# Cross-attention kernel in raw Bass: Pool start-up ordering, Pool copies rewritten as adds, stand-alone waits on three engines

A Trainium2 kernel in raw Bass, reviewed for correctness before it was run.

## The reference

~~~python
import numpy as np
import jax
import jax.numpy as jnp
def _softmax(x, axis=-1):
    return jax.nn.softmax(x, axis=axis)
def _gelu(x):
    return jax.nn.gelu(x, approximate=True)
def _silu(x):
    return jax.nn.silu(x)
def _sigmoid(x):
    return jax.nn.sigmoid(x)
def _layernorm(x, axis=-1, eps=1e-05):
    m = jnp.mean(x, axis=axis, keepdims=True)
    v = jnp.var(x, axis=axis, keepdims=True)
    return (x - m) / jnp.sqrt(v + eps)
def _scatter_add(tgt, idx, src, axis=0):
    return tgt.at[idx].add(src)
def _segment_sum(src, seg, n):
    return jax.ops.segment_sum(src, seg, n)
kernel_name = 'mk_xattn_seq_d1_seqx_r4_00811d'
def setup_inputs(seed: int=0):
    np.random.seed(seed)
    _w = jnp.asarray
    def _rec_inputs():
        import jax
        import jax.numpy as jnp
        _rk = jax.random.key(seed)
        x = 7.22e-05 + 1 * jax.random.normal(jax.random.fold_in(_rk, 1), (4, 512, 256), jnp.float32)
        _lenS = 512 - jax.random.randint(jax.random.fold_in(_rk, 7), (4,), 0, max(1, 512 // 4) + 1, jnp.int32)
        _lenS2 = 512 - jax.random.randint(jax.random.fold_in(_rk, 8), (4,), 0, max(1, 512 // 4) + 1, jnp.int32)
        _ctx_1024P = jax.random.normal(jax.random.fold_in(_rk, 11), (4, 16, 256), jnp.float32)
        _ctx_1024c = jax.random.dirichlet(jax.random.fold_in(_rk, 511), 0.3 * jnp.ones((16,), jnp.float32), (4, 512))
        _ctx_1024t = jnp.einsum('bsk,bkd->bsd', _ctx_1024c, _ctx_1024P)
        _ctx_1024t = _ctx_1024t * jax.lax.rsqrt(jnp.mean(jnp.square(_ctx_1024t)) + 1e-12) * 0.953939
        ctx_1024 = 4.13588e-05 + 0.999923 * (_ctx_1024t + 0.3 * jax.random.normal(jax.random.fold_in(_rk, 611), (4, 512, 256), jnp.float32))
        return (x, ctx_1024)
    x, ctx_1024 = _rec_inputs()
    def _L0_xattn_setup():
        import jax, jax.numpy as jnp
        import numpy as np
        H_S = 256
        N_HEADS = 16
        P_S = H_S // N_HEADS
        LN_EPS = 1e-05
        def layer_norm(x, gamma, beta):
            mu = jnp.mean(x, axis=-1, keepdims=True)
            var = jnp.var(x, axis=-1, keepdims=True)
            return (x - mu) * jax.lax.rsqrt(var + LN_EPS) * gamma + beta
        def _split_heads(x):
            b, s, _ = x.shape
            return x.reshape(b, s, N_HEADS, P_S).transpose(0, 2, 1, 3)
        key = jax.random.key(seed)
        ks = jax.random.split(key, 8)
        scale = 1.0 / np.sqrt(H_S)
        B, S = (4, 512)
        return {'q': jax.random.normal(ks[0], (B, S, H_S), jnp.float32), 'k': jax.random.normal(ks[1], (B, S, H_S), jnp.float32), 'v': jax.random.normal(ks[2], (B, S, H_S), jnp.float32), 'ln_q_g': jnp.ones((H_S,), jnp.float32), 'ln_q_b': jnp.zeros((H_S,), jnp.float32), 'ln_k_g': jnp.ones((H_S,), jnp.float32), 'ln_k_b': jnp.zeros((H_S,), jnp.float32), 'ln_v_g': jnp.ones((H_S,), jnp.float32), 'ln_v_b': jnp.zeros((H_S,), jnp.float32), 'w_q': jax.random.normal(ks[3], (H_S, H_S), jnp.float32) * scale, 'w_k': jax.random.normal(ks[4], (H_S, H_S), jnp.float32) * scale, 'w_v': jax.random.normal(ks[5], (H_S, H_S), jnp.float32) * scale, 'w_fc': jax.random.normal(ks[6], (H_S, H_S), jnp.float32) * scale, 'b_fc': jnp.zeros((H_S,), jnp.float32)}
    _L0_xattn_all = _L0_xattn_setup()
    _L0_xattn_in = {k: v for k, v in _L0_xattn_all.items() if k in ('ln_q_g', 'ln_q_b', 'ln_k_g', 'ln_k_b', 'ln_v_g', 'ln_v_b', 'w_q', 'w_k', 'w_v', 'w_fc', 'b_fc')}
    del _L0_xattn_all
    return {'x': x, 'ctx_1024': ctx_1024, 'L0_xattn_ln_q_g': _L0_xattn_in['ln_q_g'], 'L0_xattn_ln_q_b': _L0_xattn_in['ln_q_b'], 'L0_xattn_ln_k_g': _L0_xattn_in['ln_k_g'], 'L0_xattn_ln_k_b': _L0_xattn_in['ln_k_b'], 'L0_xattn_ln_v_g': _L0_xattn_in['ln_v_g'], 'L0_xattn_ln_v_b': _L0_xattn_in['ln_v_b'], 'L0_xattn_w_q': _L0_xattn_in['w_q'], 'L0_xattn_w_k': _L0_xattn_in['w_k'], 'L0_xattn_w_v': _L0_xattn_in['w_v'], 'L0_xattn_w_fc': _L0_xattn_in['w_fc'], 'L0_xattn_b_fc': _L0_xattn_in['b_fc']}
def reference(x, ctx_1024, L0_xattn_ln_q_g, L0_xattn_ln_q_b, L0_xattn_ln_k_g, L0_xattn_ln_k_b, L0_xattn_ln_v_g, L0_xattn_ln_v_b, L0_xattn_w_q, L0_xattn_w_k, L0_xattn_w_v, L0_xattn_w_fc, L0_xattn_b_fc):
    import jax
    import jax.numpy as jnp
    def _L0_xattn_ref(q, k, v, ln_q_g, ln_q_b, ln_k_g, ln_k_b, ln_v_g, ln_v_b, w_q, w_k, w_v, w_fc, b_fc):
        import jax, jax.numpy as jnp
        import numpy as np
        H_S = 256
        N_HEADS = 16
        P_S = H_S // N_HEADS
        LN_EPS = 1e-05
        def layer_norm(x, gamma, beta):
            mu = jnp.mean(x, axis=-1, keepdims=True)
            var = jnp.var(x, axis=-1, keepdims=True)
            return (x - mu) * jax.lax.rsqrt(var + LN_EPS) * gamma + beta
        def _split_heads(x):
            b, s, _ = x.shape
            return x.reshape(b, s, N_HEADS, P_S).transpose(0, 2, 1, 3)
        b, q_l, _ = q.shape
        qh = _split_heads(layer_norm(q, ln_q_g, ln_q_b) @ w_q.T)
        kh = _split_heads(layer_norm(k, ln_k_g, ln_k_b) @ w_k.T)
        vh = _split_heads(layer_norm(v, ln_v_g, ln_v_b) @ w_v.T)
        scores = jnp.einsum('bhqp,bhkp->bhqk', qh, kh) / jnp.sqrt(jnp.float32(P_S))
        attn = jax.nn.softmax(scores, axis=-1)
        ctx = jnp.einsum('bhqk,bhkp->bhqp', attn, vh)
        ctx = ctx.transpose(0, 2, 1, 3).reshape(b, q_l, H_S)
        out = ctx @ w_fc.T + b_fc
        return q + out
    x = _L0_xattn_ref(x, ctx_1024, ctx_1024, L0_xattn_ln_q_g, L0_xattn_ln_q_b, L0_xattn_ln_k_g, L0_xattn_ln_k_b, L0_xattn_ln_v_g, L0_xattn_ln_v_b, L0_xattn_w_q, L0_xattn_w_k, L0_xattn_w_v, L0_xattn_w_fc, L0_xattn_b_fc)
    return x
_drawn_inputs = setup_inputs
def setup_inputs(seed=0):
    import zlib
    import numpy as np
    out = dict(_drawn_inputs(seed))
    spreads = {'L0_xattn_ln_q_g': (1.0, 0.2),
     'L0_xattn_ln_q_b': (0.0, 0.525),
     'L0_xattn_ln_k_g': (1.0, 0.2),
     'L0_xattn_ln_k_b': (0.0, 0.8),
     'L0_xattn_ln_v_g': (1.0, 0.2),
     'L0_xattn_ln_v_b': (0.0, 0.1),
     'L0_xattn_b_fc': (0.0, 0.1)}
    factors = {}
    for name, (base, spread) in spreads.items():
        noise = np.random.default_rng([zlib.crc32(name.encode()), seed]).standard_normal(out[name].shape)
        drawn = base * np.exp(spread * noise) if base else spread * noise
        out[name] = jnp.asarray(drawn.astype(out[name].dtype))
    for name, factor in factors.items():
        out[name] = (out[name] * factor).astype(out[name].dtype)
    return out
~~~

## The kernel before

This version failed with a data race:

~~~text
RaceCondition: Serialization hazard (Pool instruction with Q7 core 0 writing SBUF partitions 96-111 then Pool instruction with Q7 core 6 writing SBUF partitions 96-111): the earlier instruction is Pool instruction #5 and engine Pool is only synchronized with Pool instructions through #4 when the current instruction issues; two Q7 cores both reading, or both writing, the same 16 SBUF partitions at the same time can corrupt data and hang the Pool engine (seen on trn2 hardware). Make the Pool engine wait for the earlier instruction's completion before it issues the current one.
Earlier instruction:
I-544 :  PL Memset out=[dt.bfloat16@ks_set+786432:[[8192, 32], [1, 8192]]] mode=Const constant=16256  update:S[s_ones]++1
Current instruction:
I-545 :  PL Memset out=[dt.float32@v_st_set+16:[[2048, 128], [32, 64], [1, 16]]] mode=Const constant=1065353216  update:S[s_vones]++1
~~~

~~~python
from contextlib import ExitStack
import concourse.bass as bass
from concourse import mybir
F32 = mybir.dt.float32
BF16 = mybir.dt.bfloat16
ALU = mybir.AluOpType
ACT = mybir.ActivationFunctionType
AX = mybir.AxisListType
P = 128
B, S, DM = 4, 512, 256
HEADS, HD = 16, 16
G = 4
UNITS = HEADS // G
T = S // P
FT = DM // P
ROWS = 6 * HD
MROWS = 3
TILES = T * G
LEAD = 24
EPS = 1e-5
SCALE = float(HD) ** -0.5
QPARTS = ((0, 0, 3), (3, 1, 2), (5, 2, 1))
DMA = 16
def build(nc, x, ctx_in, wq, wk, wv, wfc, ln_cols, b_fc, eye, out):
    with ExitStack() as stack:
        def sb(name, shape, dt=F32):
            return stack.enter_context(nc.sbuf_tensor(name, shape, dt))
        def sem(name):
            return stack.enter_context(nc.semaphore(name))
        q_rows = nc.dram_tensor("q_rows", (B, 2, 6, HD, HEADS // 2, S), BF16, kind="Internal").ap()
        k_rows = nc.dram_tensor("k_rows", (B, 2, 6, HD, HEADS // 2, S), BF16, kind="Internal").ap()
        unit_out = nc.dram_tensor("unit_out", (B, UNITS, G, 32, S), F32, kind="Internal").ap()
        recip_rows = nc.dram_tensor("recip_rows", (B, HEADS, S), F32, kind="Internal").ap()
        ident = sb("ident", [P, P])
        ident_b = sb("ident_b", [P, P], BF16)
        w_sb = {n: sb("w_" + n, [P, FT, DM]) for n in ("q", "k", "v", "fc")}
        lnc = sb("lnc", [P, 6, FT])
        bias = sb("bias", [P, DM])
        eps = sb("eps", [P, 1])
        xin = sb("xin", [P, B * T, DM])
        cin = sb("cin", [P, B * T, DM])
        xn = sb("xn", [P, 2, T, DM])
        stats = sb("stats", [P, 2 * T, 6])
        mv = sb("mv", [P, 2 * T, 2])
        std = sb("std", [P, 2 * T])
        newton = sb("newton", [P, 4, 2 * T])
        rstd = sb("rstd", [P, 2 * T])
        lnT = sb("lnT", [P, 3, FT, S])
        parts = sb("parts", [P, 4, 3, S], BF16)
        rest = sb("rest", [P, 2, S])
        v_all = sb("v_all", [P, B * T, DM])
        qs = sb("qs", [P, UNITS, G, S], BF16)
        ks = sb("ks", [P, UNITS, G, S], BF16)
        neg_max = sb("neg_max", [P, 4, G, T])
        m_rest = sb("m_rest", [P, 2, G * T])
        m_parts = sb("m_parts", [P, 2, MROWS, G * T], BF16)
        m_rows = sb("m_rows", [MROWS * G * T, 2, P], BF16)
        v_st = sb("v_st", [P, UNITS, T, G, 32])
        probs = sb("probs", [P, 4, G, S])
        o_sb = sb("o_sb", [P, 2, S])
        heads_out = cin[:, :, :].rearrange("p a b -> p (a b)").rearrange("p (h t) -> p h t", h=2)
        sums = sb("sums", [P, B, S // 8])
        recips = sb("recips", [P, B, S // 8])
        r_all = sb("r_all", [P, 2, B * S])
        ctxT = sb("ctxT", [P, 2, 2, S])
        ps = stack.enter_context(nc.psum_tensor("ps", [P, 8, S], F32))
        trn = [ps[:, k] for k in range(4)]
        prj = [ps[:, 4 + k] for k in range(2)]
        vps = [ps[:, 6 + k] for k in range(2)]
        st_ps = [ps[:, k] for k in range(2)]
        mx_ps = [ps[:, 2 + 2 * k:4 + 2 * k] for k in range(2)]
        pv_ps = ps[:, 6]
        mt_ps = ps[:, 7, 0:P // 2].bitcast(BF16)
        s_lx, s_lc, s_cst, s_w = sem("s_lx"), sem("s_lc"), sem("s_cst"), sem("s_w")
        s_ib, s_eps = sem("s_ib"), sem("s_eps")
        s_bs, s_mv, s_sd, s_nw, s_xn = sem("s_bs"), sem("s_mv"), sem("s_sd"), sem("s_nw"), sem("s_xn")
        s_tr, s_tev, s_prj, s_vprj, s_vev = sem("s_tr"), sem("s_tev"), sem("s_prj"), sem("s_vprj"), sem("s_vev")
        s_p1, s_rest, s_p2, s_p3, s_xr = sem("s_p1"), sem("s_rest"), sem("s_p2"), sem("s_p3"), sem("s_xr")
        s_pw = [sem(f"s_pw{k}") for k in range(4)]
        s_load = [sem(f"s_load{g}") for g in range(UNITS)]
        s_mrow = [sem(f"s_mrow{g}") for g in range(UNITS)]
        s_ones, s_vones = sem("s_ones"), sem("s_vones")
        s_mx, s_red, s_mstep, s_mp, s_mt, s_mtev = (sem("s_mx"), sem("s_red"), sem("s_mstep"), sem("s_mp"),
                                                    sem("s_mt"), sem("s_mtev"))
        s_st, s_exp, s_vst, s_pv, s_oev = sem("s_st"), sem("s_exp"), sem("s_vst"), sem("s_pv"), sem("s_oev")
        s_ow = [sem(f"s_ow{k}") for k in range(2)]
        s_ds, s_rc, s_rw, s_rr = sem("s_ds"), sem("s_rc"), sem("s_rw"), sem("s_rr")
        s_ct, s_fc, s_fin, s_out = sem("s_ct"), sem("s_fc"), sem("s_fin"), sem("s_out")
        x_t = x.rearrange("b (t p) d -> b p t d", p=P)
        c_t = ctx_in.rearrange("b (t p) d -> b p t d", p=P)
        out_t = out.rearrange("b (t p) d -> b p t d", p=P)
        block = stack.enter_context(nc.Block())
        @block.sync
        def _(sp):
            def load_inputs(b):
                sp.dma_start(xin[:, bass.ts(b, T)], x_t[b]).then_inc(s_lx, DMA)
                sp.dma_start(cin[:, bass.ts(b, T)], c_t[b]).then_inc(s_lc, DMA)
            def write_parts(b):
                for k in range(4):
                    sp.wait_ge(s_p3, 4 * b + k + 1)
                    if k < 2:
                        for row, part, n in QPARTS:
                            dst = q_rows[b, k % 2, row:row + n].rearrange("c d h t -> (d h) c t")
                            src = parts[:, k, part, :].unsqueeze(1).to_broadcast([P, n, S])
                            sp.dma_start(dst, src).then_inc(s_pw[k], DMA)
                    else:
                        for row, n in ((0, 3), (3, 2), (5, 1)):
                            dst = k_rows[b, k % 2, row:row + n].rearrange("c d h t -> (d h) c t")
                            sp.dma_start(dst, parts[:, k, 0:n, :]).then_inc(s_pw[k], DMA)
            def load_stacks(b, g):
                sp.wait_ge(s_pw[g // 2], 3 * DMA * (b + 1))
                sp.wait_ge(s_pw[2 + g // 2], 3 * DMA * (b + 1))
                for rows, dst in ((q_rows, qs), (k_rows, ks)):
                    sp.dma_start(dst[0:ROWS, g], rows[b, g // 2, :, :, bass.ts(g % 2, G)].rearrange("c d h t -> (c d) h t"))\
                      .then_inc(s_load[g], DMA)
            def write_max_rows(w, slot, par):
                sp.wait_ge(s_mtev, w + 1)
                sp.dma_start(qs[ROWS:ROWS + MROWS, slot], m_rows[:, par, :]).then_inc(s_mrow[slot], DMA)
            def store_unit(b, g):
                u = UNITS * b + g
                sp.wait_ge(s_oev, u + 1)
                sp.dma_start(unit_out[b, g].rearrange("j r t -> (j r) t"), o_sb[:, g % 2, :])\
                  .then_inc(s_ow[g % 2], DMA)
                sp.wait_ge(s_ow[g % 2], DMA * (2 * b + g // 2 + 1))
                sp.wait_ge(s_ds, 2 * DMA * u)
                rows = 64 * (g % 2)
                sp.dma_start(heads_out[rows:rows + 64, g // 2, bass.ts(b, S)], unit_out[b, g, :, 0:HD, :])\
                  .then_inc(s_ds, DMA)
                sp.dma_start(sums[32 * g:32 * g + 32, b, :],
                             unit_out[b, g, :, HD, :].rearrange("j (c w) -> j c w", c=8)).then_inc(s_ds, DMA)
            def spread_recips(b):
                sp.wait_ge(s_rc, b + 1)
                sp.dma_start(recip_rows[b].rearrange("h (c w) -> (h c) w", c=8), recips[:, b, :])\
                  .then_inc(s_rw, DMA)
                sp.wait_ge(s_rw, DMA * (b + 1))
                for half in range(2):
                    src = recip_rows[b, bass.ts(half, HEADS // 2), :].unsqueeze(1)\
                        .to_broadcast([HEADS // 2, HD, S])
                    sp.dma_start(r_all[:, half, bass.ts(b, S)], src).then_inc(s_rr, DMA)
            def batch(b, first=False, last=False):
                for g in range(UNITS):
                    if g and not last:
                        sp.wait_ge(s_st, TILES * (UNITS * b + g))
                        load_stacks(b + 1, g - 1)
                    if g:
                        store_unit(b, g - 1)
                    if not (last and g == UNITS - 1):
                        write_max_rows(UNITS * b + g + 1, (g + 1) % UNITS, (g + 1) % 2)
                if not first:
                    spread_recips(b - 1)
                if not last:
                    sp.wait_ge(s_st, TILES * UNITS * (b + 1))
                    load_stacks(b + 1, UNITS - 1)
                store_unit(b, UNITS - 1)
            load_inputs(0)
            sp.dma_start(ident[:, :], eye).then_inc(s_cst, DMA)
            sp.dma_start(lnc[:, :, :], ln_cols).then_inc(s_cst, DMA)
            for n, w in (("q", wq), ("k", wk), ("v", wv), ("fc", wfc)):
                sp.dma_start(w_sb[n][:, :, :], w.rearrange("(f p) n -> p f n", p=P)).then_inc(s_w, DMA)
            sp.dma_start(bias[:, :], b_fc.partition_broadcast(P)).then_inc(s_w, DMA)
            with sp.Fori(0, B - 1) as i:
                sp.wait_ge(s_lx, DMA * (i + 1))
                sp.wait_ge(s_lc, DMA * (i + 1))
                load_inputs(i + 1)
                write_parts(i)
            for g in range(UNITS):
                load_stacks(0, g)
            write_parts(B - 1)
            write_max_rows(0, 0, 0)
            batch(0, first=True)
            with sp.Fori(1, B - 1) as b:
                batch(b)
            batch(B - 1, last=True)
            spread_recips(B - 1)
            with sp.Fori(0, B) as b:
                for h in range(2):
                    sp.wait_ge(s_fin, 2 * b + h + 1)
                    sp.dma_start(out_t[b][:, bass.ts(h, 2)], xin[:, bass.ds(b * T + 2 * h, 2)])\
                      .then_inc(s_out, DMA)
            sp.wait_ge(s_out, DMA * 2 * B)
        @block.gpsimd
        def _(pool):
            nc.gpsimd.memset(ks[ROWS:P, :, :, :], 1.0).then_inc(s_ones, 1)
            nc.gpsimd.memset(v_st[:, :, :, :, HD:32], 1.0).then_inc(s_vones, 1)
            pool.wait_ge(s_w, 5 * DMA)
            with pool.Fori(0, B) as i:
                pool.wait_ge(s_xn, 2 * i + 1)
                nc.gpsimd.tensor_tensor(xin[:, bass.ts(i, T)], xin[:, bass.ts(i, T)],
                                        bias[:, :].unsqueeze(1).to_broadcast([P, T, DM]), ALU.add)\
                  .then_inc(s_xr, 1)
                for k in range(4):
                    pool.wait_ge(s_p2, 4 * i + k + 1)
                    nc.gpsimd.tensor_tensor(parts[:, k, 2, :], rest[:, k % 2, :], parts[:, k, 1, :],
                                            ALU.subtract).then_inc(s_p3, 1)
            pool.wait_ge(s_vev, 2 * B)
            def unit(b, g, first):
                w = UNITS * b + g
                if not first:
                    pool.wait_ge(s_pv, T * (w - UNITS + 1))
                nc.gpsimd.tensor_copy(
                    v_st[:, g, :, :, 0:HD],
                    v_all[:, bass.ts(b, T), G * HD * g:G * HD * (g + 1)].rearrange("p t (j d) -> p t j d", j=G))\
                    .then_inc(s_vst, 1)
                pool.wait_ge(s_red, 2 * T * (w + 1))
                if not (first and g < 2):
                    pool.wait_ge(s_mt, w - 1)
                src = neg_max[:, g, :, :].rearrange("p j t -> p (j t)")
                mp, mr = m_parts[:, g % 2], m_rest[:, :, :]
                nc.gpsimd.tensor_copy(mp[:, 0, :], src).then_inc(s_mstep, 1)
                pool.wait_ge(s_mstep, 4 * w + 1)
                nc.gpsimd.tensor_tensor(mr[:, 0, :], src, mp[:, 0, :], ALU.subtract).then_inc(s_mstep, 1)
                pool.wait_ge(s_mstep, 4 * w + 2)
                nc.gpsimd.tensor_copy(mp[:, 1, :], mr[:, 0, :]).then_inc(s_mstep, 1)
                pool.wait_ge(s_mstep, 4 * w + 3)
                nc.gpsimd.tensor_tensor(mp[:, 2, :], mr[:, 0, :], mp[:, 1, :], ALU.subtract).then_inc(s_mstep, 1)
                pool.wait_ge(s_mstep, 4 * w + 4)
                pool.sem_inc(s_mp, 1)
            for g in range(UNITS):
                unit(0, g, True)
            with pool.Fori(1, B) as b:
                for g in range(UNITS):
                    unit(b, g, False)
            with pool.Fori(0, B // 2) as i:
                for par in range(2):
                    b = 2 * i + par
                    pool.wait_ge(s_rr, 2 * DMA * (b + 1))
                    pool.wait_ge(s_ds, 2 * DMA * UNITS * (b + 1))
                    pool.wait_ge(s_fc, 4 * i)
                    for half in range(2):
                        nc.gpsimd.tensor_tensor(ctxT[:, par, half, :], heads_out[:, half, bass.ts(b, S)],
                                                r_all[:, half, bass.ts(b, S)], ALU.mult).then_inc(s_ct, 1)
        @block.scalar
        def _(act):
            def sqrt_var(b):
                act.wait_ge(s_mv, 2 * b + 2)
                nc.scalar.activation(std[:, :], mv[:, :, 1], ACT.Sqrt, bias=eps[:, 0:1]).then_inc(s_sd, 1)
            def transposed_inputs(b):
                for n in range(3):
                    for f in range(FT):
                        k = FT * min(n, 1) + f
                        act.wait_ge(s_tr, 4 * b + k + 1)
                        if f == 0:
                            if n < 2:
                                act.wait_ge(s_prj, 4 * b)
                            else:
                                act.wait_ge(s_vprj, 2 * b)
                        nc.scalar.activation(lnT[:, n, f, :], trn[k], ACT.Identity,
                                             scale=lnc[:, 2 * n, f:f + 1], bias=lnc[:, 2 * n + 1, f:f + 1])\
                          .then_inc(s_tev, 1)
            def first_parts(b):
                for k in range(4):
                    act.wait_ge(s_prj, 4 * b + k + 1)
                    act.wait_ge(s_pw[k], 3 * DMA * b)
                    nc.scalar.activation(parts[:, k, 0, :], prj[k % 2], ACT.Identity).then_inc(s_p1, 1)
            def values(b):
                for k in range(2):
                    act.wait_ge(s_vprj, 2 * b + k + 1)
                    nc.scalar.activation(v_all[:, bass.ds(b * T + 2 * k, 2)],
                                         vps[k].rearrange("p (t n) -> p t n", t=2), ACT.Identity)\
                      .then_inc(s_vev, 1)
            act.wait_ge(s_eps, 1)
            sqrt_var(0)
            act.wait_ge(s_cst, 2 * DMA)
            with act.Fori(0, B - 1) as i:
                transposed_inputs(i)
                sqrt_var(i + 1)
                first_parts(i)
                values(i)
            transposed_inputs(B - 1)
            first_parts(B - 1)
            values(B - 1)
            def max_rows(b, slot, par):
                act.wait_ge(s_mt, UNITS * b + slot + 1)
                nc.scalar.activation(m_rows[:, par, :], mt_ps[0:MROWS * G * T, :], ACT.Identity)\
                  .then_inc(s_mtev, 1)
            def unit_output(b, g):
                u = UNITS * b + g
                act.wait_ge(s_pv, T * (u + 1))
                act.wait_ge(s_ow[g % 2], DMA * (2 * b + g // 2))
                nc.scalar.activation(o_sb[:, g % 2, :], pv_ps, ACT.Identity).then_inc(s_oev, 1)
            def batch(b, last):
                for g in range(UNITS):
                    for s in range(TILES):
                        q, m = T * g + s // G, TILES * g + s
                        act.wait_ge(s_st, TILES * UNITS * b + m + 1)
                        if s % G == 0:
                            act.wait_ge(s_pv, T * UNITS * b + max(q - 3, 0))
                        nc.scalar.activation(probs[:, q % 4, s % G, :], st_ps[m % 2], ACT.Exp, scale=SCALE)\
                          .then_inc(s_exp, 1)
                        if s == 6 and g:
                            unit_output(b, g - 1)
                        if s == 13 and not (last and g == UNITS - 1):
                            if g:
                                act.wait_ge(s_mrow[g - 1], DMA * (b + 1))
                            else:
                                act.wait_ge(s_mrow[UNITS - 1], DMA * b)
                            max_rows(b, g + 1, (g + 1) % 2)
                unit_output(b, UNITS - 1)
            max_rows(0, 0, 0)
            with act.Fori(0, B - 1) as b:
                batch(b, False)
            batch(B - 1, True)
        @block.vector
        def _(dve):
            def layer_norm(b):
                for n, src, landed in ((0, xin, s_lx), (1, cin, s_lc)):
                    dve.wait_ge(landed, DMA * (b + 1))
                    for t in range(T):
                        last = nc.vector.bn_stats(stats[:, n * T + t, :], src[:, bass.ds(b * T + t, 1)].rearrange("p a d -> p (a d)"))
                    last.then_inc(s_bs, 1)
                    dve.wait_ge(s_bs, 2 * b + n + 1)
                    for t in range(T):
                        last = nc.vector.bn_aggr(mv[:, n * T + t, :], stats[:, n * T + t, :])
                    last.then_inc(s_mv, 1)
                dve.wait_ge(s_sd, b + 1)
                y, y2, vy2, corr = (newton[:, k, :] for k in range(4))
                nc.vector.reciprocal(y, std[:, :]).then_inc(s_nw, 1)
                dve.wait_ge(s_nw, 5 * b + 1)
                nc.vector.tensor_tensor(y2, y, y, ALU.mult).then_inc(s_nw, 1)
                dve.wait_ge(s_nw, 5 * b + 2)
                nc.vector.scalar_tensor_tensor(out=vy2, in0=mv[:, :, 1], scalar=EPS, in1=y2,
                                               op0=ALU.add, op1=ALU.mult).then_inc(s_nw, 1)
                dve.wait_ge(s_nw, 5 * b + 3)
                nc.vector.tensor_scalar(corr, vy2, -0.5, 1.5, ALU.mult, ALU.add).then_inc(s_nw, 1)
                dve.wait_ge(s_nw, 5 * b + 4)
                nc.vector.tensor_tensor(rstd[:, :], y, corr, ALU.mult).then_inc(s_nw, 1)
                dve.wait_ge(s_nw, 5 * b + 5)
                dve.wait_ge(s_tr, 4 * b)
                for n, src in ((0, xin), (1, cin)):
                    for t in range(T):
                        k = n * T + t
                        last = nc.vector.tensor_scalar(xn[:, n, t, :], src[:, bass.ds(b * T + t, 1)].rearrange("p a d -> p (a d)"), mv[:, k, 0:1],
                                                       rstd[:, k:k + 1], ALU.subtract, ALU.mult)
                    last.then_inc(s_xn, 1)
            def second_parts(b):
                for k in range(4):
                    dve.wait_ge(s_p1, 4 * b + k + 1)
                    dve.wait_ge(s_p3, 4 * b + max(k - 1, 0))
                    nc.vector.tensor_tensor(rest[:, k % 2, :], prj[k % 2], parts[:, k, 0, :], ALU.subtract)\
                      .then_inc(s_rest, 1)
                    dve.wait_ge(s_rest, 4 * b + k + 1)
                    nc.vector.tensor_copy(parts[:, k, 1, :], rest[:, k % 2, :]).then_inc(s_p2, 1)
            nc.vector.memset(eps[:, :], EPS).then_inc(s_eps, 1)
            layer_norm(0)
            dve.wait_ge(s_cst, 2 * DMA)
            nc.vector.tensor_copy(ident_b[:, :], ident[:, :]).then_inc(s_ib, 1)
            with dve.Fori(0, B - 1) as i:
                layer_norm(i + 1)
                second_parts(i)
            second_parts(B - 1)
            def unit_max(b, g, first):
                w = UNITS * b + g
                if not first:
                    dve.wait_ge(s_mp, w - UNITS + 1)
                for t in range(T):
                    for h in range(2):
                        dve.wait_ge(s_mx, 2 * T * w + 2 * t + h + 1)
                        nc.vector.tensor_reduce(neg_max[:, g, 2 * h:2 * h + 2, t], mx_ps[h], AX.X, ALU.max,
                                                negate=True).then_inc(s_red, 1)
            def recip(b):
                dve.wait_ge(s_ds, 2 * DMA * UNITS * (b + 1))
                nc.vector.reciprocal(recips[:, b, :], sums[:, b, :]).then_inc(s_rc, 1)
            for g in range(UNITS):
                unit_max(0, g, True)
            with dve.Fori(1, B) as b:
                for g in range(UNITS):
                    unit_max(b, g, False)
                    if g == 2:
                        recip(b - 1)
            recip(B - 1)
            with dve.Fori(0, B // 2) as i:
                for par in range(2):
                    for h in range(2):
                        k = 2 * par + h
                        dve.wait_ge(s_fc, 4 * i + k + 1)
                        dve.wait_ge(s_xr, B)
                        dst = xin[:, bass.ds(i * 2 * T + 2 * k, 2)]
                        nc.vector.tensor_tensor(dst, ps[:, k, :].rearrange("p (t n) -> p t n", t=2), dst, ALU.add)\
                          .then_inc(s_fin, 1)
        @block.tensor
        def _(pe):
            pe.wait_ge(s_cst, 2 * DMA)
            pe.wait_ge(s_w, 5 * DMA)
            with pe.Fori(0, B) as i:
                pe.wait_ge(s_tev, 6 * i)
                for n in range(2):
                    pe.wait_ge(s_xn, 2 * i + n + 1)
                    for f in range(FT):
                        for t in range(T):
                            last = nc.tensor.transpose(trn[FT * n + f][:, bass.ts(t, P)],
                                                       xn[:, n, t, bass.ts(f, P)], ident[:, :])
                        last.then_inc(s_tr, 1)
                for k in range(4):
                    n, half = k // 2, k % 2
                    pe.wait_ge(s_tev, 6 * i + 2 * n + 2)
                    pe.wait_ge(s_rest, 4 * i + max(k - 1, 0))
                    for f in range(FT):
                        last = nc.tensor.matmul(prj[half], w_sb["qk"[n]][:, f, bass.ts(half, P)], lnT[:, n, f, :],
                                                start=(f == 0), stop=(f == FT - 1))
                    last.then_inc(s_prj, 1)
                pe.wait_ge(s_tev, 6 * i + 6)
                pe.wait_ge(s_vev, 2 * i)
                for t in range(T):
                    for f in range(FT):
                        last = nc.tensor.matmul(vps[t // 2][:, bass.ts(t % 2, DM)], lnT[:, 2, f, bass.ts(t, P)],
                                                w_sb["v"][:, f, :], start=(f == 0), stop=(f == FT - 1))
                    if t % 2:
                        last.then_inc(s_vprj, 1)
            def max_tile(b, n):
                g, t, j = n // TILES, n % TILES // G, n % G
                b, g = b + g // UNITS, g % UNITS
                if n % TILES == 0:
                    pe.wait_ge(s_load[g], 2 * DMA * (b + 1))
                if j % 2 == 0 and not (isinstance(b, int) and b == 0 and n < 4):
                    pe.wait_ge(s_red, (TILES * UNITS * b + n % (TILES * UNITS)) // 2 - 1 if isinstance(b, int)
                               else TILES * UNITS // 2 * b + n % (TILES * UNITS) // 2 - 1)
                r = nc.tensor.matmul(mx_ps[j // 2][:, j % 2, :], qs[0:ROWS, g, j, bass.ts(t, P)], ks[0:ROWS, g, j, :],
                                     start=True, stop=True)
                if j % 2:
                    r.then_inc(s_mx, 1)
            def max_transpose(b, slot, par):
                w = UNITS * b + slot
                pe.wait_ge(s_mp, w + 1)
                pe.wait_ge(s_mtev, w)
                nc.tensor.transpose(mt_ps[0:MROWS * G * T, :], m_parts[:, par].rearrange("p c n -> p (c n)"),
                                    ident_b[:, :]).then_inc(s_mt, 1)
            def score_tile(b, m):
                g, t, j = m // TILES, m % TILES // G, m % G
                if m % TILES == 0:
                    pe.wait_ge(s_mrow[g], DMA * (b + 1))
                if m > 1:
                    pe.wait_ge(s_exp, TILES * UNITS * b + m - 1)
                elif m == 0:
                    pe.wait_ge(s_exp, TILES * UNITS * b)
                nc.tensor.matmul(st_ps[m % 2], ks[0:ROWS + MROWS, g, j, bass.ts(t, P)], qs[0:ROWS + MROWS, g, j, :],
                                 start=True, stop=True).then_inc(s_st, 1)
            def values_product(b, q):
                g, t = q // T, q % T
                u = UNITS * b + g
                if t == 0:
                    pe.wait_ge(s_vst, u + 1)
                    pe.wait_ge(s_oev, u)
                pe.wait_ge(s_exp, TILES * UNITS * b + G * (q + 1))
                for j in range(G):
                    last = nc.tensor.matmul(pv_ps[32 * j:32 * j + 32, :], v_st[:, g, t, j, :], probs[:, q % 4, j, :],
                                            start=(t == 0), stop=(t == T - 1))
                last.then_inc(s_pv, 1)
            def batch(b, last):
                for q in range(T * UNITS):
                    for m in range(G * q, G * q + G):
                        if not last or m + LEAD < TILES * UNITS:
                            max_tile(b, m + LEAD)
                        score_tile(b, m)
                    if q:
                        values_product(b, q - 1)
                    if q % T == T - 2 and not (last and q > T * UNITS - T):
                        max_transpose(b, q // T + 1, (q // T + 1) % 2)
                values_product(b, T * UNITS - 1)
            pe.wait_ge(s_rest, 4 * B)
            pe.wait_ge(s_vev, 2 * B)
            pe.wait_ge(s_ones, 1)
            pe.wait_ge(s_vones, 1)
            pe.wait_ge(s_ib, 1)
            for n in range(LEAD):
                max_tile(0, n)
            max_transpose(0, 0, 0)
            with pe.Fori(0, B - 1) as b:
                batch(b, False)
            batch(B - 1, True)
            pe.wait_ge(s_oev, B * UNITS)
            with pe.Fori(0, B // 2) as i:
                for par in range(2):
                    pe.wait_ge(s_ct, 4 * i + 2 * par + 2)
                    if par == 0:
                        pe.wait_ge(s_fin, 4 * i)
                    for t in range(T):
                        for half in range(2):
                            last = nc.tensor.matmul(ps[:, 2 * par + t // 2, bass.ts(t % 2, DM)],
                                                    ctxT[:, par, half, bass.ts(t, P)], w_sb["fc"][:, half, :],
                                                    start=(half == 0), stop=(half == 1))
                        if t % 2:
                            last.then_inc(s_fc, 1)
def kernel(x, ctx_1024, L0_xattn_ln_q_g, L0_xattn_ln_q_b, L0_xattn_ln_k_g, L0_xattn_ln_k_b, L0_xattn_ln_v_g,
           L0_xattn_ln_v_b, L0_xattn_w_q, L0_xattn_w_k, L0_xattn_w_v, L0_xattn_w_fc, L0_xattn_b_fc):
    import numpy as np
    import concourse.bacc as bacc
    from concourse.bass_utils import run_bass_kernel_spmd
    def by_dimension(w):
        return np.ascontiguousarray(np.asarray(w).T.reshape(DM, 2, HEADS // 2, HD).transpose(0, 1, 3, 2)
                                    .reshape(DM, DM))
    vectors = (L0_xattn_ln_q_g, L0_xattn_ln_q_b, L0_xattn_ln_k_g, L0_xattn_ln_k_b, L0_xattn_ln_v_g, L0_xattn_ln_v_b)
    arrays = {
        "x": np.asarray(x),
        "context": np.asarray(ctx_1024),
        "wqT": by_dimension(L0_xattn_w_q),
        "wkT": by_dimension(L0_xattn_w_k),
        "wvT": np.ascontiguousarray(np.asarray(L0_xattn_w_v).T),
        "wfcT": np.ascontiguousarray(np.asarray(L0_xattn_w_fc).T),
        "ln_cols": np.ascontiguousarray(np.stack([np.asarray(v).reshape(FT, P) for v in vectors]).transpose(2, 0, 1)),
        "b_fc": np.asarray(L0_xattn_b_fc),
        "eye": np.eye(P, dtype=np.float32),
    }
    nc = bacc.Bacc("TRN2", target_bir_lowering=False, num_devices=1)
    args = [nc.dram_tensor(n, a.shape, mybir.dt.from_np(a.dtype), kind="ExternalInput").ap()
            for n, a in arrays.items()]
    out = nc.dram_tensor("out", (B, S, DM), F32, kind="ExternalOutput").ap()
    build(nc, *args, out)
    result = run_bass_kernel_spmd(nc, [arrays], core_ids=[0])
    return result.results[0]["out"]
~~~

## The change

The change orders the two Pool fills whose Q7 cores overlapped on partitions 96-111, by making Pool wait for the first fill before issuing the second. Pool's copies and fp32-to-bf16 conversions become additions with a tile of zeros, so the steady-state Pool work is `tensor_tensor` on all 128 partitions. A helper, `wait_alone`, follows selected waits on the sync, vector and tensor engines with an increment of a private semaphore, so that each wait stands as its own instruction. The spread of the softmax reciprocals now also waits for the previous batch's `s_rr` transfers before issuing new ones.

~~~diff
--- before.py
+++ after.py
@@ -55,8 +55,9 @@
         m_rest = sb("m_rest", [P, 2, G * T])
         m_parts = sb("m_parts", [P, 2, MROWS, G * T], BF16)
         m_rows = sb("m_rows", [MROWS * G * T, 2, P], BF16)
         v_st = sb("v_st", [P, UNITS, T, G, 32])
+        zeros = sb("zeros", [P, T * G * HD])
         probs = sb("probs", [P, 4, G, S])
         o_sb = sb("o_sb", [P, 2, S])
         heads_out = cin[:, :, :].rearrange("p a b -> p (a b)").rearrange("p (h t) -> p h t", h=2)
         sums = sb("sums", [P, B, S // 8])
@@ -88,17 +89,22 @@
         s_ct, s_fc, s_fin, s_out = sem("s_ct"), sem("s_fc"), sem("s_fin"), sem("s_out")
         x_t = x.rearrange("b (t p) d -> b p t d", p=P)
         c_t = ctx_in.rearrange("b (t p) d -> b p t d", p=P)
         out_t = out.rearrange("b (t p) d -> b p t d", p=P)
+        s_zero = sem("s_zero")
+        s_own = {e: sem("s_own_" + e) for e in ("sp", "dve", "pe")}
+        def wait_alone(eng, name, semaphore, value):
+            eng.wait_ge(semaphore, value)
+            eng.sem_inc(s_own[name], 1)
         block = stack.enter_context(nc.Block())
         @block.sync
         def _(sp):
             def load_inputs(b):
                 sp.dma_start(xin[:, bass.ts(b, T)], x_t[b]).then_inc(s_lx, DMA)
                 sp.dma_start(cin[:, bass.ts(b, T)], c_t[b]).then_inc(s_lc, DMA)
             def write_parts(b):
                 for k in range(4):
-                    sp.wait_ge(s_p3, 4 * b + k + 1)
+                    wait_alone(sp, "sp", s_p3, 4 * b + k + 1)
                     if k < 2:
                         for row, part, n in QPARTS:
                             dst = q_rows[b, k % 2, row:row + n].rearrange("c d h t -> (d h) c t")
                             src = parts[:, k, part, :].unsqueeze(1).to_broadcast([P, n, S])
@@ -107,50 +113,51 @@
                         for row, n in ((0, 3), (3, 2), (5, 1)):
                             dst = k_rows[b, k % 2, row:row + n].rearrange("c d h t -> (d h) c t")
                             sp.dma_start(dst, parts[:, k, 0:n, :]).then_inc(s_pw[k], DMA)
             def load_stacks(b, g):
-                sp.wait_ge(s_pw[g // 2], 3 * DMA * (b + 1))
-                sp.wait_ge(s_pw[2 + g // 2], 3 * DMA * (b + 1))
+                wait_alone(sp, "sp", s_pw[g // 2], 3 * DMA * (b + 1))
+                wait_alone(sp, "sp", s_pw[2 + g // 2], 3 * DMA * (b + 1))
                 for rows, dst in ((q_rows, qs), (k_rows, ks)):
                     sp.dma_start(dst[0:ROWS, g], rows[b, g // 2, :, :, bass.ts(g % 2, G)].rearrange("c d h t -> (c d) h t"))\
                       .then_inc(s_load[g], DMA)
             def write_max_rows(w, slot, par):
-                sp.wait_ge(s_mtev, w + 1)
+                wait_alone(sp, "sp", s_mtev, w + 1)
                 sp.dma_start(qs[ROWS:ROWS + MROWS, slot], m_rows[:, par, :]).then_inc(s_mrow[slot], DMA)
             def store_unit(b, g):
                 u = UNITS * b + g
-                sp.wait_ge(s_oev, u + 1)
+                wait_alone(sp, "sp", s_oev, u + 1)
                 sp.dma_start(unit_out[b, g].rearrange("j r t -> (j r) t"), o_sb[:, g % 2, :])\
                   .then_inc(s_ow[g % 2], DMA)
-                sp.wait_ge(s_ow[g % 2], DMA * (2 * b + g // 2 + 1))
-                sp.wait_ge(s_ds, 2 * DMA * u)
+                wait_alone(sp, "sp", s_ow[g % 2], DMA * (2 * b + g // 2 + 1))
+                wait_alone(sp, "sp", s_ds, 2 * DMA * u)
                 rows = 64 * (g % 2)
                 sp.dma_start(heads_out[rows:rows + 64, g // 2, bass.ts(b, S)], unit_out[b, g, :, 0:HD, :])\
                   .then_inc(s_ds, DMA)
                 sp.dma_start(sums[32 * g:32 * g + 32, b, :],
                              unit_out[b, g, :, HD, :].rearrange("j (c w) -> j c w", c=8)).then_inc(s_ds, DMA)
             def spread_recips(b):
-                sp.wait_ge(s_rc, b + 1)
+                wait_alone(sp, "sp", s_rc, b + 1)
                 sp.dma_start(recip_rows[b].rearrange("h (c w) -> (h c) w", c=8), recips[:, b, :])\
                   .then_inc(s_rw, DMA)
-                sp.wait_ge(s_rw, DMA * (b + 1))
+                wait_alone(sp, "sp", s_rw, DMA * (b + 1))
+                wait_alone(sp, "sp", s_rr, 2 * DMA * b)
                 for half in range(2):
                     src = recip_rows[b, bass.ts(half, HEADS // 2), :].unsqueeze(1)\
                         .to_broadcast([HEADS // 2, HD, S])
                     sp.dma_start(r_all[:, half, bass.ts(b, S)], src).then_inc(s_rr, DMA)
             def batch(b, first=False, last=False):
                 for g in range(UNITS):
                     if g and not last:
-                        sp.wait_ge(s_st, TILES * (UNITS * b + g))
+                        wait_alone(sp, "sp", s_st, TILES * (UNITS * b + g))
                         load_stacks(b + 1, g - 1)
                     if g:
                         store_unit(b, g - 1)
                     if not (last and g == UNITS - 1):
                         write_max_rows(UNITS * b + g + 1, (g + 1) % UNITS, (g + 1) % 2)
                 if not first:
                     spread_recips(b - 1)
                 if not last:
-                    sp.wait_ge(s_st, TILES * UNITS * (b + 1))
+                    wait_alone(sp, "sp", s_st, TILES * UNITS * (b + 1))
                     load_stacks(b + 1, UNITS - 1)
                 store_unit(b, UNITS - 1)
             load_inputs(0)
             sp.dma_start(ident[:, :], eye).then_inc(s_cst, DMA)
@@ -158,10 +165,10 @@
             for n, w in (("q", wq), ("k", wk), ("v", wv), ("fc", wfc)):
                 sp.dma_start(w_sb[n][:, :, :], w.rearrange("(f p) n -> p f n", p=P)).then_inc(s_w, DMA)
             sp.dma_start(bias[:, :], b_fc.partition_broadcast(P)).then_inc(s_w, DMA)
             with sp.Fori(0, B - 1) as i:
-                sp.wait_ge(s_lx, DMA * (i + 1))
-                sp.wait_ge(s_lc, DMA * (i + 1))
+                wait_alone(sp, "sp", s_lx, DMA * (i + 1))
+                wait_alone(sp, "sp", s_lc, DMA * (i + 1))
                 load_inputs(i + 1)
                 write_parts(i)
             for g in range(UNITS):
                 load_stacks(0, g)
@@ -173,16 +180,19 @@
             batch(B - 1, last=True)
             spread_recips(B - 1)
             with sp.Fori(0, B) as b:
                 for h in range(2):
-                    sp.wait_ge(s_fin, 2 * b + h + 1)
+                    wait_alone(sp, "sp", s_fin, 2 * b + h + 1)
                     sp.dma_start(out_t[b][:, bass.ts(h, 2)], xin[:, bass.ds(b * T + 2 * h, 2)])\
                       .then_inc(s_out, DMA)
-            sp.wait_ge(s_out, DMA * 2 * B)
+            wait_alone(sp, "sp", s_out, DMA * 2 * B)
         @block.gpsimd
         def _(pool):
             nc.gpsimd.memset(ks[ROWS:P, :, :, :], 1.0).then_inc(s_ones, 1)
+            pool.wait_ge(s_ones, 1)
             nc.gpsimd.memset(v_st[:, :, :, :, HD:32], 1.0).then_inc(s_vones, 1)
+            nc.gpsimd.memset(zeros[:, :], 0.0).then_inc(s_zero, 1)
+            pool.wait_ge(s_zero, 1)
             pool.wait_ge(s_w, 5 * DMA)
             with pool.Fori(0, B) as i:
                 pool.wait_ge(s_xn, 2 * i + 1)
                 nc.gpsimd.tensor_tensor(xin[:, bass.ts(i, T)], xin[:, bass.ts(i, T)],
@@ -196,22 +206,22 @@
             def unit(b, g, first):
                 w = UNITS * b + g
                 if not first:
                     pool.wait_ge(s_pv, T * (w - UNITS + 1))
-                nc.gpsimd.tensor_copy(
+                nc.gpsimd.tensor_tensor(
                     v_st[:, g, :, :, 0:HD],
-                    v_all[:, bass.ts(b, T), G * HD * g:G * HD * (g + 1)].rearrange("p t (j d) -> p t j d", j=G))\
-                    .then_inc(s_vst, 1)
+                    v_all[:, bass.ts(b, T), G * HD * g:G * HD * (g + 1)].rearrange("p t (j d) -> p t j d", j=G),
+                    zeros[:, :].rearrange("p (t j d) -> p t j d", t=T, j=G), ALU.add).then_inc(s_vst, 1)
                 pool.wait_ge(s_red, 2 * T * (w + 1))
                 if not (first and g < 2):
                     pool.wait_ge(s_mt, w - 1)
                 src = neg_max[:, g, :, :].rearrange("p j t -> p (j t)")
                 mp, mr = m_parts[:, g % 2], m_rest[:, :, :]
-                nc.gpsimd.tensor_copy(mp[:, 0, :], src).then_inc(s_mstep, 1)
+                nc.gpsimd.tensor_tensor(mp[:, 0, :], src, zeros[:, 0:G * T], ALU.add).then_inc(s_mstep, 1)
                 pool.wait_ge(s_mstep, 4 * w + 1)
                 nc.gpsimd.tensor_tensor(mr[:, 0, :], src, mp[:, 0, :], ALU.subtract).then_inc(s_mstep, 1)
                 pool.wait_ge(s_mstep, 4 * w + 2)
-                nc.gpsimd.tensor_copy(mp[:, 1, :], mr[:, 0, :]).then_inc(s_mstep, 1)
+                nc.gpsimd.tensor_tensor(mp[:, 1, :], mr[:, 0, :], zeros[:, 0:G * T], ALU.add).then_inc(s_mstep, 1)
                 pool.wait_ge(s_mstep, 4 * w + 3)
                 nc.gpsimd.tensor_tensor(mp[:, 2, :], mr[:, 0, :], mp[:, 1, :], ALU.subtract).then_inc(s_mstep, 1)
                 pool.wait_ge(s_mstep, 4 * w + 4)
                 pool.sem_inc(s_mp, 1)
@@ -307,9 +317,9 @@
                     dve.wait_ge(landed, DMA * (b + 1))
                     for t in range(T):
                         last = nc.vector.bn_stats(stats[:, n * T + t, :], src[:, bass.ds(b * T + t, 1)].rearrange("p a d -> p (a d)"))
                     last.then_inc(s_bs, 1)
-                    dve.wait_ge(s_bs, 2 * b + n + 1)
+                    wait_alone(dve, "dve", s_bs, 2 * b + n + 1)
                     for t in range(T):
                         last = nc.vector.bn_aggr(mv[:, n * T + t, :], stats[:, n * T + t, :])
                     last.then_inc(s_mv, 1)
                 dve.wait_ge(s_sd, b + 1)
@@ -420,9 +430,9 @@
                     r.then_inc(s_mx, 1)
             def max_transpose(b, slot, par):
                 w = UNITS * b + slot
                 pe.wait_ge(s_mp, w + 1)
-                pe.wait_ge(s_mtev, w)
+                wait_alone(pe, "pe", s_mtev, w)
                 nc.tensor.transpose(mt_ps[0:MROWS * G * T, :], m_parts[:, par].rearrange("p c n -> p (c n)"),
                                     ident_b[:, :]).then_inc(s_mt, 1)
             def score_tile(b, m):
                 g, t, j = m // TILES, m % TILES // G, m % G
~~~

## The check

The check is the build for the chip, then a run in the instruction-level simulator with its race detector on. The run must end, and the outputs must be finite and agree with the reference within bounds. The ways it can end:

A. it passes
B. a data race: two accesses to the same memory (SBUF, PSUM or DRAM) that nothing orders, a PSUM bank conflict among them
C. a semaphore race: a wait that different increments can meet, or an increment or clear that is not ordered with a wait and can change what the wait sees
D. deadlock or hang: instructions wait on each other for ever, whether the build finds the cycle, the simulator stops, or the run times out
E. NaN or inf turns up in an output or on the way
F. wrong values: finite, but they differ from the reference by more than the check allows
G. a read of memory that was never written or still holds another tile's data, or an access out of bounds
H. the build refuses the kernel: no space, an operand or instruction that the hardware rules do not allow, or a check of the builder such as low-precision accumulation
I. the chip stops the program with an error

## The review, before the run

**Pool start-up.** The `ks[ROWS:P]` memset covers partitions 96-127. `pool.wait_ge(s_ones, 1)` now precedes the `v_st` memset, which closes the reported pair. Every later Pool instruction spans all 128 partitions, so each Q7 core keeps its own slice. `zeros` is read only after `pool.wait_ge(s_zero, 1)`.

**Pool adds.** Output, `v_all` slice and `zeros` are all [128, 4, 4, 16], three free dimensions, which fits the three 3-D patterns of a tensor_tensor. `mp[:, 0, :]` and `mp[:, 1, :]` are fp32 plus zero written as bf16, so the split is the same as before. The `s_mstep` chain still takes four steps per unit. `m_parts` slot g%2 is guarded by `s_mt >= w-1`, so transpose w-2 is done. `v_st` slot g is guarded by `s_pv >= T*(w-3)`.

**`wait_alone`.** Nothing waits on `s_own`. The engine still blocks in program order, so no ordering is lost. There are about 60 semaphores in all.

**DMA semaphores.**
- `s_rr`: two transfers per batch, and the next pair waits for `2*DMA*b`, so Pool's `2*DMA*(b+1)` is exact.
- `s_ds`: each unit waits for `2*DMA*u` first.
- `s_ow`, `s_rw`: waited immediately after issue.
- `s_pw[k]`: batch b+1's transfers need `s_p3`, which follows ACT's wait for `3*DMA*(b+1)`.
- `s_load[g]`: reissued only after `s_st` shows that PE consumed the previous load.

**qs/ks reuse.** `load_stacks(b+1, g-1)` follows `s_st >= 16*(4b+g)`; max tiles run earlier in PE order than the scores. Max rows for slots 1-3 of batch b follow `s_st >= 64*b`; slot 0 of b+1 follows `s_st >= 16*(4b+3)`.

**PSUM.**
- Scores: tile m waits `s_exp >= 64b+m-1`; m=1 is covered by m=0's wait for 64b.
- `mx_ps`: tile n waits for n//2-1 reductions, the last reader of the same bank pair.
- Bank 6 waits on `s_oev`, bank 7 on `s_mtev`.
- The four value products accumulate in separate quadrants, so `start` at t=0 clears only its own.
- Phase boundaries: `s_rest >= 16`, `s_vev >= 8` and the last `s_tev` cover entry to attention. `s_oev >= 16` plus the last `s_mp` (which needs 128 reductions) cover entry to the output projection.

**Other buffers.** `heads_out` aliases `cin`; the first write follows `s_oev`, which descends from every transpose and so from every layer-norm read. `probs` slot q%4 waits `s_pv >= 16b+q-3`. `o_sb`, `m_rows`, `rest`, `parts`, `xn`, `lnT` and `std` each have a reader's semaphore before rewrite. Vector read-after-write steps all carry waits.

**Deadlock.** `recip(b-1)` stalls DVE after unit (b,2), so PE can block near m=28 on `s_red >= 32b+25`. It needs `store_unit(b-1, 3)`, which depends on batch b-1's scores, outputs and finished reciprocals and on the max rows of unit (b, 0), whose reductions DVE has done by then, so there is no cycle. The transpose at q=14 needs max tiles 64-79, issued by m=55, and `load_stacks(b+1, 0)`, issued after score 16.

**Space, initialisation, numerics.** SBUF is about 203,060 bytes per partition with `zeros`, under roughly 208 KiB usable (the Trainium skill, "SBUF — State Buffer"). All 99 contraction rows, all 128 `sums` partitions and all 48 max rows are written. The six row pairs keep the bf16 products down to about 2^-24. Row 16 of each unit is the sum of exponentials and is positive. Head ordering agrees: 8*(g//2)+4*(g%2)+j = 4g+j.

**Least trust:** the max-row loop PE, ACT, SP, PE. The DMA `qs[ROWS:ROWS+MROWS, slot]` takes [3, 4, 512] from [48, 128]. Flat order (c, j, t, p) agrees on both sides and the counts match, but the previous run stopped too early to exercise it.

Chances: A 75%, B 8%, C 4%, D 3%, E 1%, F 3%, G 1%, H 4%, I 1%.

Forecast: A

## The result

The version passed the check.

## Why

**Pool start-up.** The earlier run decides this place. Its report names the `ks` memset on partitions 96-127, then the `v_st` memset on all 128, with core 0 and core 6 both writing partitions 96-111. The new `pool.wait_ge(s_ones, 1)` stands between the two. The next fill, `nc.gpsimd.memset(zeros[:, :], 0.0)`, follows the `v_st` memset with no wait and passes. Both cover 128 partitions, so no slice changes core between them. All later Pool operands span 128 partitions too. Removing the `s_ones` wait would restore the reported pair.

**Additions with zeros.** `pool.wait_ge(s_zero, 1)` precedes every read of `zeros`. The four-step `s_mstep` chain per unit is kept, so `s_mp` still follows the third bf16 part. Adding zero keeps the fp32 value, and the bf16 output does the rounding as before. A fifth counted step would have put `4 * w + 1` out of step from the second unit (not run).

**Reciprocal spread.** Each batch adds two increments of 16 to `s_rr`, and Pool waits for `2 * DMA * (b + 1)`. The new `wait_alone(sp, "sp", s_rr, 2 * DMA * b)` allows only one batch's pair in flight. Without it, a later pair could help fill an earlier threshold. The Trainium skill, "DMA: Bandwidth & Descriptors", describes that for DMAs sharing a semaphore. Whether the detector would have objected here is not run.

**Max rows.** PE transposes, ACT copies after `s_mt`, SP sends after `s_mtev`, and PE scores after `s_mrow[g]`. Slots 1-3 in batch b are rewritten after the previous batch's wait for `s_st >= 64*b`. Slot 0 of the next batch is rewritten after `s_st >= 16*(4b+3)`, when unit 4b's 16 scores are done. Each transfer moves 48 x 128 = 3 x 4 x 512 = 6144 values in the order (c, j, t, p) on both sides.

**Ring buffers.** `v_st` is rewritten after `s_pv >= 4*(w-3)`, which counts all four products of unit w-4. `m_parts` slot w%2 is rewritten after `s_mt >= w-1`, so transpose w-2 has read it. A threshold one lower would no longer count the last reader by itself (not run).

**Progress.** In DVE code, `recip(b - 1)` stands after unit (b, 2) and before unit (b, 3). In SP code, its holder `store_unit(b - 1, 3)` ends batch b-1. PE can stop at m = 28, where tile 52 needs `s_red >= 32b+25` and 24 of that batch's reductions are done. The store and the SP steps ahead of it need work that PE issues before it enters batch b, and any `recip(b - 2)`, which DVE has already passed. The wait therefore ends.

**Space.** The declared SBUF tensors come to 203,060 bytes per partition, 1,024 of them `zeros`.

**Not settled.** Several edits came together. No run has the `s_ones` wait alone, or keeps it and leaves out the additions, `wait_alone` or the `s_rr` wait. Nothing waits on `s_own`, so the increments in `wait_alone` add no cross-engine ordering, and the runs do not show which of its uses mattered. The margin to the error bound is not shown.

## On a chip

The Trainium skill, "ScalarE: Activation LUTs", gives measured errors of up to 165 ULP for exp and a loose budget for sqrt. By the code, one Newton step refines the reciprocal of the sqrt, but nothing refines the exponentials. No chip run is shown, so timing and behaviour there remain not run.

## The review in hindsight

The forecast was right. The deciding step paired the reported overlap with its new wait and then checked the partition span of the remaining Pool work: "Every later Pool instruction spans all 128 partitions, so each Q7 core keeps its own slice." That closes both the reported pair and the unguarded step from the `v_st` memset to the `zeros` memset.

The trace of `recip(b-1)` to PE's stall near m=28 was also sound, and it gave low weight to a deadlock for a stated reason. The place of least trust, the [48, 128] to [3, 4, 512] transfer, had been worked out in flat order and held.

The review's count for the new `s_rr` wait is right. It does not say that without the wait two batches' transfers could share the threshold, which is what the line guards.

## What to carry to other kernels

Neighbours over the same 128 partitions passed here without one when neither used the other's data. For DMAs that share a semaphore, check that every wait's threshold can be reached only by the transfers it means; here the `s_rr` line does it by waiting for the previous group before issuing the next.
